# A change to a kernel

A Trainium2 kernel in Tile. Each change is traced through the code before it is run; then its result is given, and at the end why.

## The inputs

From the reference program:

~~~python
kernel_name = 'mk_sandwich_d1_jaxref_r4_2e9ffb'
_drawn_inputs = setup_inputs
def setup_inputs(seed: int=0):
    np.random.seed(seed)
    _w = jnp.asarray
    def _L0_attn_setup():
        import math
        import jax, jax.numpy as jnp
        import numpy as np
        N_HEADS = 16
        D_EMBED = 256
        key = jax.random.key(seed)
        ks = jax.random.split(key, 5)
        b, l, d = (2, 512, D_EMBED)
        return {'x': jax.random.normal(ks[0], (b, l, d), dtype=jnp.float32), 'w_in': jax.random.normal(ks[1], (3 * d, d), dtype=jnp.float32) * 0.02, 'b_in': jax.random.normal(ks[2], (3 * d,), dtype=jnp.float32) * 0.02, 'w_out': jax.random.normal(ks[3], (d, d), dtype=jnp.float32) * 0.02, 'b_out': jax.random.normal(ks[4], (d,), dtype=jnp.float32) * 0.02}
    _L0_attn_in = _L0_attn_setup()
    def _L0_ffn_setup():
        import jax, jax.numpy as jnp
        import numpy as np
        B, S, D, F, E, R = (4, 512, 256, 1024, 8, 4)
        key = jax.random.key(seed)
        ks = jax.random.split(key, 8)
        s_in = 1.0 / np.sqrt(D)
        s_ff = 1.0 / np.sqrt(F)
        return {'hidden_states': jax.random.normal(ks[0], (B, S, D), jnp.float32), 'gate_W': jax.random.normal(ks[1], (E, D), jnp.float32) * s_in, 'gate_b': jnp.zeros((E,), jnp.float32), 'wi_W': jax.random.normal(ks[2], (F, D), jnp.float32) * s_in, 'wi_b': jnp.zeros((F,), jnp.float32), 'wo_W': jax.random.normal(ks[3], (D, F), jnp.float32) * s_ff, 'wo_b': jnp.zeros((D,), jnp.float32), 'lora_A': jax.random.normal(ks[4], (E, R, D), jnp.float32) * s_in, 'lora_B': jax.random.normal(ks[5], (E, F, R), jnp.float32) * 0.02}
    _L0_ffn_in = _L0_ffn_setup()
    _d = {'L0_attn_x': _L0_attn_in['x'], 'L0_attn_w_in': _L0_attn_in['w_in'], 'L0_attn_b_in': _L0_attn_in['b_in'], 'L0_attn_w_out': _L0_attn_in['w_out'], 'L0_attn_b_out': _L0_attn_in['b_out'], 'L0_ffn_gate_W': _L0_ffn_in['gate_W'], 'L0_ffn_gate_b': _L0_ffn_in['gate_b'], 'L0_ffn_wi_W': _L0_ffn_in['wi_W'], 'L0_ffn_wi_b': _L0_ffn_in['wi_b'], 'L0_ffn_wo_W': _L0_ffn_in['wo_W'], 'L0_ffn_wo_b': _L0_ffn_in['wo_b'], 'L0_ffn_lora_A': _L0_ffn_in['lora_A'], 'L0_ffn_lora_B': _L0_ffn_in['lora_B']}
    _x0 = _d['L0_attn_x']
    _d['L0_attn_x'] = jax.random.normal(jax.random.fold_in(jax.random.key(seed), 1), (8, 512, 256), dtype=_x0.dtype)
    del _x0
    return _d
def setup_inputs(seed=0):
    import zlib
    import numpy as np
    out = dict(_drawn_inputs(seed))
    spreads = {'L0_ffn_gate_b': (0.0, 0.1), 'L0_ffn_wi_b': (0.0, 0.1), 'L0_ffn_wo_b': (0.0, 0.1)}
    factors = {}
    for name, (base, spread) in spreads.items():
        noise = np.random.default_rng([zlib.crc32(name.encode()), seed]).standard_normal(out[name].shape)
        drawn = base * np.exp(spread * noise) if base else spread * noise
        out[name] = jnp.asarray(drawn.astype(out[name].dtype))
    for name, factor in factors.items():
        out[name] = (out[name] * factor).astype(out[name].dtype)
    return out
~~~

## The kernel

This version passes the check below.

~~~python
from contextlib import ExitStack
import numpy as np
import concourse.bass as bass
import concourse.tile as tile
from concourse import mybir
from concourse._compat import with_exitstack
from concourse.masks import make_identity
F32 = mybir.dt.float32
AF = mybir.ActivationFunctionType
ALU = mybir.AluOpType
AX = mybir.AxisListType
P = 128
H = 16
HD = 16
NE = 8
R = 4
EPS = 1e-5
SCALE = 0.25
@with_exitstack
def kernel_body(
    ctx: ExitStack,
    tc: tile.TileContext,
    x: bass.AP,
    wqk: bass.AP,
    bqk: bass.AP,
    wv: bass.AP,
    bv: bass.AP,
    wout: bass.AP,
    bout: bass.AP,
    wga: bass.AP,
    gb: bass.AP,
    wi: bass.AP,
    wib: bass.AP,
    lb: bass.AP,
    wo: bass.AP,
    wob: bass.AP,
    out: bass.AP,
):
    nc = tc.nc
    B, L, D = x.shape
    NC = L // P
    ND = D // P
    NF = wi.shape[2] // P
    NG = H // 4
    const = ctx.enter_context(tc.tile_pool(name="const", bufs=1))
    io = ctx.enter_context(tc.tile_pool(name="io", bufs=3))
    work = ctx.enter_context(tc.tile_pool(name="work", bufs=2))
    small = ctx.enter_context(tc.tile_pool(name="small", bufs=3))
    ps_s = ctx.enter_context(tc.tile_pool(name="ps_s", bufs=3, space=bass.MemoryType.PSUM))
    ps_w = ctx.enter_context(tc.tile_pool(name="ps_w", bufs=2, space=bass.MemoryType.PSUM))
    xts = {}
    def load_x(b):
        xts[b] = io.tile([P, NC, D], F32, tag="xt", name=f"xt_{b}")
        nc.sync.dma_start(out=xts[b], in_=x[b].rearrange("(p c) d -> p c d", c=NC))
    load_x(0)
    def resident(name, src):
        t = const.tile(list(src.shape), F32, tag=name, name=name)
        nc.sync.dma_start(out=t, in_=src)
        return t
    def on_all_partitions(name, src):
        t = const.tile([P, src.shape[0]], F32, tag=name, name=name)
        nc.sync.dma_start(out=t, in_=src.partition_broadcast(P))
        return t
    wqk_sb = resident("wqk", wqk)
    bqk_sb = resident("bqk", bqk)
    wv_sb = resident("wv", wv)
    bv_sb = on_all_partitions("bv", bv)
    load_x(1)
    wout_sb = resident("wout", wout)
    bout_sb = on_all_partitions("bout", bout)
    wga_sb = resident("wga", wga)
    gb_sb = on_all_partitions("gb", gb)
    wi_sb = resident("wi", wi)
    wib_sb = resident("wib", wib)
    lb_sb = resident("lb", lb)
    wo_sb = resident("wo", wo)
    wob_sb = on_all_partitions("wob", wob)
    ident = const.tile([P, P], F32, tag="ident", name="ident")
    make_identity(nc, ident)
    mhalf = const.tile([P, NC], F32, tag="mhalf", name="mhalf")
    nc.gpsimd.memset(mhalf, -0.5)
    rank = const.tile([P, NE], F32, tag="rank", name="rank")
    for e in range(NE):
        nc.gpsimd.memset(rank[:, e : e + 1], float(NE - e))
    bq_sb = const.tile([P, NG], F32, tag="bq", name="bq")
    nc.vector.tensor_scalar_mul(bq_sb, bqk_sb[:, 0, :], SCALE)
    def over_tokens(v, n):
        return v.unsqueeze(1).to_broadcast([P, NC, n])
    def rstd_of(mv, name):
        rstd = small.tile([P, NC], F32, tag="rstd", name=name)
        nc.gpsimd.tensor_scalar(rstd, mv[:, :, 1], EPS, None, ALU.add)
        nc.gpsimd.tensor_tensor(rstd, rstd, mhalf, ALU.pow)
        return rstd
    def stats_of(src, c, st, mv):
        nc.vector.bn_stats(st[:, c, :], src[:, c, :])
        nc.vector.bn_aggr(mv[:, c, :], st[:, c, :])
    def others_first(n):
        for _ in range(n):
            yield
    def layernorm(src, name):
        st = small.tile([P, NC, nc.vector.BN_STATS_DIM], F32, tag="st", name=f"st_{name}")
        mv = small.tile([P, NC, nc.vector.BN_AGGR_DIM], F32, tag="mv", name=f"mv_{name}")
        for c in range(NC):
            stats_of(src, c, st, mv)
        yield
        rstd = rstd_of(mv, f"rstd_{name}")
        dst = work.tile([P, NC, D], F32, tag="ln", name=f"ln_{name}")
        for c in range(NC):
            nc.gpsimd.tensor_scalar(
                dst[:, c, :], src[:, c, :], mv[:, c, 0:1], rstd[:, c : c + 1],
                ALU.subtract, ALU.mult,
            )
        yield from others_first(4)
        return dst
    def transposed(src, name, tag):
        dst = work.tile([P, ND, L], F32, tag="T", name=f"{tag}_{name}")
        for dc in range(ND):
            ps = ps_w.tile([P, L], F32, tag="ps", name=f"pst_{tag}_{name}_{dc}")
            for c in range(NC):
                nc.tensor.transpose(
                    ps[:, c * P : (c + 1) * P], src[:, c, dc * P : (dc + 1) * P], ident
                )
            nc.vector.tensor_copy(dst[:, dc, :], ps)
            yield
        return dst
    def project(b, st):
        xn = yield from layernorm(xts[b], f"x_{b}")
        xnT = yield from transposed(xn, f"{b}", "xnT")
        qk = work.tile([P, 2, NG, L], F32, tag="qk", name=f"qk_{b}")
        for g in range(NG):
            for t in range(2):
                ps = ps_w.tile([P, L], F32, tag="ps", name=f"psqk_{b}_{g}_{t}")
                for dc in range(ND):
                    nc.tensor.matmul(
                        ps, wqk_sb[:, dc, t, g, :], xnT[:, dc, :],
                        start=(dc == 0), stop=(dc == ND - 1),
                    )
                nc.scalar.activation(
                    qk[:, t, g, :], ps, AF.Identity,
                    bias=(bq_sb[:, g : g + 1], bqk_sb[:, 1, g : g + 1])[t],
                    scale=(SCALE, 1.0)[t],
                )
                yield
        v = work.tile([P, NC, D], F32, tag="v", name=f"v_{b}")
        for c in range(NC):
            ps = ps_w.tile([P, L], F32, tag="ps", name=f"psv_{b}_{c}")
            for dc in range(ND):
                nc.tensor.matmul(
                    ps[:, :D], xnT[:, dc, c * P : (c + 1) * P], wv_sb[:, dc, :],
                    start=(dc == 0), stop=(dc == ND - 1),
                )
            nc.vector.tensor_add(v[:, c, :], ps[:, :D], bv_sb)
            yield
        st["qk"], st["v"] = qk, v
    def scores(b, st):
        qk = st["qk"]
        esum = work.tile([P, NC, H], F32, tag="esum", name=f"esum_{b}")
        for c in range(NC):
            for g in range(NG):
                for j in range(2):
                    sc = ps_s.tile([P, 2, L], F32, tag="sc", name=f"sc_{b}_{c}_{g}_{j}")
                    for i in range(2):
                        r0 = 32 * (2 * j + i)
                        nc.tensor.matmul(
                            sc[:, i, :],
                            qk[r0 : r0 + HD, 0, g, c * P : (c + 1) * P],
                            qk[r0 : r0 + HD, 1, g, :],
                            start=True, stop=True,
                        )
                    nmax = small.tile([P, 2], F32, tag="nmax", name=f"nmax_{b}_{c}_{g}_{j}")
                    nc.vector.tensor_reduce(nmax, sc, AX.X, ALU.max, negate=True)
                    for i in range(2):
                        h = 4 * g + 2 * j + i
                        nc.scalar.activation(
                            sc[:, i, :], sc[:, i, :], AF.Exp, bias=nmax[:, i : i + 1],
                            accum_out=esum[:, c, h : h + 1],
                        )
                    yield
        st["esum"] = esum
    def attend_and_feed(b, st):
        esum, v = st["esum"], st["v"]
        rden = small.tile([P, NC, H], F32, tag="rden", name=f"rden_{b}")
        nc.vector.reciprocal(rden, esum)
        asum = small.tile([P, NC, H], F32, tag="asum", name=f"asum_{b}")
        nc.vector.tensor_mul(asum, esum, rden)
        o = work.tile([P, NC, D], F32, tag="o", name=f"o_{b}")
        nc.gpsimd.tensor_tensor(
            o.rearrange("p c (h d) -> p (c h) d", d=HD),
            v.rearrange("p c (h d) -> p (c h) d", d=HD),
            asum.rearrange("p c h -> p (c h)").unsqueeze(2).to_broadcast([P, NC * H, HD]),
            ALU.mult,
        )
        yield from others_first(3)
        oT = yield from transposed(o, f"{b}", "oT")
        y = work.tile([P, NC, D], F32, tag="y", name=f"y_{b}")
        for c in range(NC):
            ps = ps_w.tile([P, L], F32, tag="ps", name=f"psy_{b}_{c}")
            for dc in range(ND):
                nc.tensor.matmul(
                    ps[:, :D], oT[:, dc, c * P : (c + 1) * P], wout_sb[:, dc, :],
                    start=(dc == 0), stop=(dc == ND - 1),
                )
            nc.vector.tensor_add(y[:, c, :], ps[:, :D], bout_sb)
            yield
        yn = yield from layernorm(y, f"y_{b}")
        x1 = work.tile([P, NC, D], F32, tag="x1", name=f"x1_{b}")
        nc.gpsimd.tensor_tensor(x1, xts.pop(b), yn, ALU.add)
        yield
        x2 = yield from layernorm(x1, f"x1_{b}")
        x2T = yield from transposed(x2, f"{b}", "x2T")
        psg = ps_w.tile([P, NC, NE + NE * R], F32, tag="ps", name=f"psg_{b}")
        for c in range(NC):
            for dc in range(ND):
                nc.tensor.matmul(
                    psg[:, c, :], x2T[:, dc, c * P : (c + 1) * P], wga_sb[:, dc, :],
                    start=(dc == 0), stop=(dc == ND - 1),
                )
        yield
        lg = small.tile([P, NC, NE], F32, tag="lg", name=f"lg_{b}")
        nc.vector.tensor_add(lg, psg[:, :, :NE], over_tokens(gb_sb, NE))
        best = small.tile([P, NC], F32, tag="best", name=f"best_{b}")
        nc.vector.tensor_reduce(best, lg, AX.X, ALU.max)
        nc.vector.tensor_tensor(
            lg, lg, best.unsqueeze(2).to_broadcast([P, NC, NE]), ALU.is_equal
        )
        nc.vector.tensor_mul(lg, lg, over_tokens(rank, NE))
        first = small.tile([P, NC], F32, tag="first", name=f"first_{b}")
        nc.vector.tensor_reduce(first, lg, AX.X, ALU.max)
        mask = small.tile([P, NC, NE], F32, tag="mask", name=f"mask_{b}")
        nc.vector.tensor_tensor(
            mask, lg, first.unsqueeze(2).to_broadcast([P, NC, NE]), ALU.is_equal
        )
        ax = small.tile([P, NC, NE * R], F32, tag="ax", name=f"ax_{b}")
        for c in range(NC):
            nc.vector.tensor_tensor(
                ax[:, c, :].rearrange("p (e r) -> p e r", r=R),
                psg[:, c, NE:].rearrange("p (e r) -> p e r", r=R),
                mask[:, c, :].unsqueeze(2).to_broadcast([P, NE, R]),
                ALU.mult,
            )
        yield from others_first(3)
        psa = ps_w.tile([P, L], F32, tag="ps", name=f"psa_{b}")
        for c in range(NC):
            nc.tensor.transpose(psa[: NE * R, c * P : (c + 1) * P], ax[:, c, :], ident)
        axT = work.tile([NE * R, L], F32, tag="axT", name=f"axT_{b}")
        nc.vector.tensor_copy(axT, psa[: NE * R, :])
        yield
        hT = work.tile([P, NF, L], F32, tag="hT", name=f"hT_{b}", bufs=1)
        for f in range(NF):
            ps = ps_w.tile([P, L], F32, tag="ps", name=f"psh_{b}_{f}")
            for dc in range(ND):
                nc.tensor.matmul(
                    ps, wi_sb[:, dc, f * P : (f + 1) * P], x2T[:, dc, :],
                    start=(dc == 0), stop=False,
                )
            nc.tensor.matmul(ps, lb_sb[:, f * P : (f + 1) * P], axT, start=False, stop=True)
            nc.scalar.activation(hT[:, f, :], ps, AF.Relu, bias=wib_sb[:, f : f + 1])
            yield
        z = work.tile([P, NC, D], F32, tag="z", name=f"z_{b}")
        for c in range(NC):
            ps = ps_w.tile([P, L], F32, tag="ps", name=f"psz_{b}_{c}")
            for f in range(NF):
                nc.tensor.matmul(
                    ps[:, :D], hT[:, f, c * P : (c + 1) * P], wo_sb[:, f, :],
                    start=(f == 0), stop=(f == NF - 1),
                )
            nc.vector.tensor_add(z[:, c, :], ps[:, :D], wob_sb)
            yield
        zn = yield from layernorm(z, f"z_{b}")
        res = io.tile([P, NC, D], F32, tag="res", name=f"res_{b}")
        nc.gpsimd.tensor_tensor(res, x1, zn, ALU.add)
        nc.sync.dma_start(out=out[b].rearrange("(p c) d -> p c d", c=NC), in_=res)
        yield
    state = [{} for _ in range(B)]
    for _ in project(0, state[0]):
        pass
    def beside(b):
        if b + 2 < B:
            load_x(b + 2)
        if b > 0:
            yield from attend_and_feed(b - 1, state[b - 1])
        if b + 1 < B:
            yield from project(b + 1, state[b + 1])
    for b in range(B):
        filler = beside(b)
        for _ in scores(b, state[b]):
            next(filler, None)
            next(filler, None)
        for _ in filler:
            pass
    for _ in attend_and_feed(B - 1, state[B - 1]):
        pass
def _k_major(w):
    n, k = w.shape
    return w.T.reshape(k // P, P, n).transpose(1, 0, 2)
def _laid_out(L0_attn_x, L0_attn_w_in, L0_attn_b_in, L0_attn_w_out, L0_attn_b_out,
              L0_ffn_gate_W, L0_ffn_gate_b, L0_ffn_wi_W, L0_ffn_wi_b, L0_ffn_wo_W, L0_ffn_wo_b,
              L0_ffn_lora_A, L0_ffn_lora_B):
    D = L0_attn_x.shape[-1]
    F = L0_ffn_wi_W.shape[0]
    w_in = L0_attn_w_in.reshape(H, 3, HD, D)
    b_in = L0_attn_b_in.reshape(H, 3, HD)
    wqk = np.zeros((2, H, 32, D), w_in.dtype)
    wqk[:, :, :HD] = w_in[:, :2].transpose(1, 0, 2, 3)
    bqk = np.zeros((2, H, 32), b_in.dtype)
    bqk[:, :, :HD] = b_in[:, :2].transpose(1, 0, 2)
    return {
        "x": L0_attn_x,
        "wqk": _k_major(wqk.reshape(-1, D)).reshape(P, D // P, 2, H // 4, P),
        "bqk": bqk.reshape(2, H // 4, P).transpose(2, 0, 1),
        "wv": _k_major(w_in[:, 2].reshape(-1, D)),
        "bv": b_in[:, 2].reshape(-1),
        "wout": _k_major(L0_attn_w_out),
        "bout": L0_attn_b_out,
        "wga": _k_major(np.concatenate([L0_ffn_gate_W, L0_ffn_lora_A.reshape(-1, D)])),
        "gb": L0_ffn_gate_b,
        "wi": _k_major(L0_ffn_wi_W),
        "wib": L0_ffn_wi_b.reshape(F // P, P).T,
        "lb": L0_ffn_lora_B.transpose(0, 2, 1).reshape(-1, F),
        "wo": _k_major(L0_ffn_wo_W),
        "wob": L0_ffn_wo_b,
    }
def kernel(**inputs):
    import concourse.bacc as bacc
    from concourse.bass_utils import run_bass_kernel_spmd
    nc = bacc.Bacc("TRN2", target_bir_lowering=False, num_devices=1)
    arrays, args = {}, []
    for name, a in _laid_out(**{k: np.asarray(v) for k, v in inputs.items()}).items():
        a = np.ascontiguousarray(a)
        arrays[f"in_{name}"] = a
        args.append(
            nc.dram_tensor(
                f"in_{name}", a.shape, mybir.dt.from_np(a.dtype), kind="ExternalInput"
            ).ap()
        )
    args.append(
        nc.dram_tensor("out", arrays["in_x"].shape, F32, kind="ExternalOutput").ap()
    )
    with tile.TileContext(nc) as tc:
        kernel_body(tc, *args)
    return run_bass_kernel_spmd(nc, [arrays], core_ids=[0]).results[0]["out"]
~~~

## The check

Each version is built for the chip and then run in the instruction-level simulator with its race detector on. The run must end, and the outputs must be finite and agree with the reference within bounds. A version can fail by a data race, a semaphore race, a deadlock, NaN or inf, wrong values, a read of memory that it has not written, or a refusal by the build. The simulator fills memory that was never written with NaN and refuses most reads of bytes that still belong to an earlier tile. Tile gives a tile its slot at its first write; tiles of one tag take their slots in the order in which the code first writes them, while other ready work may be reordered; a deadlock over slots is found when the kernel is built. The race detector takes semaphore waits and drains, with what follows from them, as order. Queue order serves between TensorE's matmuls and transposes, except in the row-tile case below; on another engine it does not order a compute instruction's write after an earlier compute instruction's read, whatever the distance. It also counts as data races, when nothing orders them, two engines on one PSUM bank and 32-partition quadrant, reads included; two matmuls from different row tiles of one tiling mode into one bank and quadrant; and two Pool instructions in which different Q7 cores both read or both write the same 16 partitions, the cores being counted from each operand's start partition. A wait on an engine's compute instruction covers its earlier compute instructions. Most reads of SBUF or PSUM bytes last written under another tensor's name are refused, padding included.

## Change 1, to the kernel above

~~~diff
--- before.py
+++ after.py
@@ -6,6 +6,7 @@
 from concourse._compat import with_exitstack
 from concourse.masks import make_identity
 F32 = mybir.dt.float32
+F32R = mybir.dt.float32r
 AF = mybir.ActivationFunctionType
 ALU = mybir.AluOpType
 AX = mybir.AxisListType
@@ -30,8 +31,8 @@
     wga: bass.AP,
     gb: bass.AP,
     wi: bass.AP,
-    wib: bass.AP,
     lb: bass.AP,
+    low: bass.AP,
     wo: bass.AP,
     wob: bass.AP,
     out: bass.AP,
@@ -40,41 +41,65 @@
     B, L, D = x.shape
     NC = L // P
     ND = D // P
-    NF = wi.shape[2] // P
-    NG = H // 4
+    F = wi.shape[2]
+    NF = F // P
+    NG = 2
+    NP = 4
+    GA = NE + NE * R
+    KL = lb.shape[0]
+    ER = NE * R
     const = ctx.enter_context(tc.tile_pool(name="const", bufs=1))
     io = ctx.enter_context(tc.tile_pool(name="io", bufs=3))
     work = ctx.enter_context(tc.tile_pool(name="work", bufs=2))
     small = ctx.enter_context(tc.tile_pool(name="small", bufs=3))
     ps_s = ctx.enter_context(tc.tile_pool(name="ps_s", bufs=3, space=bass.MemoryType.PSUM))
     ps_w = ctx.enter_context(tc.tile_pool(name="ps_w", bufs=2, space=bass.MemoryType.PSUM))
+    def f32(t):
+        return t.bitcast(F32)
     xts = {}
     def load_x(b):
         xts[b] = io.tile([P, NC, D], F32, tag="xt", name=f"xt_{b}")
         nc.sync.dma_start(out=xts[b], in_=x[b].rearrange("(p c) d -> p c d", c=NC))
-    load_x(0)
-    def resident(name, src):
-        t = const.tile(list(src.shape), F32, tag=name, name=name)
-        nc.sync.dma_start(out=t, in_=src)
-        return t
+    def split(hi, lo, src, eng):
+        if eng is nc.gpsimd:
+            eng.tensor_scalar(hi, src, 1.0, 0.0, ALU.mult, ALU.add)
+        else:
+            eng.tensor_copy(hi, src)
+        eng.tensor_tensor(lo, src, f32(hi), ALU.subtract)
+    def flat(t):
+        n = len(t.shape) - 1
+        if n == 1:
+            return t
+        names = "abcdef"[:n]
+        return t.rearrange(f"p {' '.join(names)} -> p ({' '.join(names)})")
+    def weight(name, src, eng, scale=None):
+        hi = const.tile(list(src.shape), F32R, tag=f"{name}h", name=f"{name}h")
+        lo = const.tile(list(src.shape), F32R, tag=f"{name}l", name=f"{name}l")
+        fs, fh, fl = flat(src), flat(hi), flat(lo)
+        n = fs.shape[1]
+        for i in range(0, n, 1024):
+            m = min(1024, n - i)
+            t = work.tile([P, 1024], F32, tag="tok", name=f"{name}_{i}")
+            nc.sync.dma_start(out=t[:, :m], in_=fs[:, i : i + m])
+            split(fh[:, i : i + m], fl[:, i : i + m], t[:, :m], eng)
+        return hi, lo
     def on_all_partitions(name, src):
         t = const.tile([P, src.shape[0]], F32, tag=name, name=name)
         nc.sync.dma_start(out=t, in_=src.partition_broadcast(P))
         return t
-    wqk_sb = resident("wqk", wqk)
-    bqk_sb = resident("bqk", bqk)
-    wv_sb = resident("wv", wv)
-    bv_sb = on_all_partitions("bv", bv)
-    load_x(1)
-    wout_sb = resident("wout", wout)
-    bout_sb = on_all_partitions("bout", bout)
-    wga_sb = resident("wga", wga)
-    gb_sb = on_all_partitions("gb", gb)
-    wi_sb = resident("wi", wi)
-    wib_sb = resident("wib", wib)
-    lb_sb = resident("lb", lb)
-    wo_sb = resident("wo", wo)
-    wob_sb = on_all_partitions("wob", wob)
+    load_x(0)
+    wqk_h = const.tile([P, ND, 2, NG, P], F32R, tag="wqkh", name="wqkh")
+    wqk_l = const.tile([P, ND, 2, NG, P], F32R, tag="wqkl", name="wqkl")
+    wqk_f = work.tile([P, ND, 2, NG, P], F32, tag="tok", name="wqk_f")
+    for dc in range(ND):
+        nc.sync.dma_start(out=wqk_f[:, dc], in_=wqk[:, dc])
+    bqk_sb = const.tile([P, 2, NG], F32, tag="bqk", name="bqk")
+    nc.sync.dma_start(out=bqk_sb, in_=bqk)
+    for dc in range(ND):
+        q_f, k_f = flat(wqk_f[:, dc, 0]), flat(wqk_f[:, dc, 1])
+        nc.vector.tensor_scalar(q_f, q_f, SCALE, None, ALU.mult)
+        split(flat(wqk_h[:, dc]), flat(wqk_l[:, dc]), flat(wqk_f[:, dc]), nc.vector)
+    nc.vector.tensor_scalar(bqk_sb[:, 0], bqk_sb[:, 0], SCALE, None, ALU.mult)
     ident = const.tile([P, P], F32, tag="ident", name="ident")
     make_identity(nc, ident)
     mhalf = const.tile([P, NC], F32, tag="mhalf", name="mhalf")
@@ -82,217 +107,376 @@
     rank = const.tile([P, NE], F32, tag="rank", name="rank")
     for e in range(NE):
         nc.gpsimd.memset(rank[:, e : e + 1], float(NE - e))
-    bq_sb = const.tile([P, NG], F32, tag="bq", name="bq")
-    nc.vector.tensor_scalar_mul(bq_sb, bqk_sb[:, 0, :], SCALE)
-    def over_tokens(v, n):
-        return v.unsqueeze(1).to_broadcast([P, NC, n])
-    def rstd_of(mv, name):
-        rstd = small.tile([P, NC], F32, tag="rstd", name=name)
-        nc.gpsimd.tensor_scalar(rstd, mv[:, :, 1], EPS, None, ALU.add)
-        nc.gpsimd.tensor_tensor(rstd, rstd, mhalf, ALU.pow)
-        return rstd
-    def stats_of(src, c, st, mv):
-        nc.vector.bn_stats(st[:, c, :], src[:, c, :])
-        nc.vector.bn_aggr(mv[:, c, :], st[:, c, :])
-    def others_first(n):
-        for _ in range(n):
-            yield
-    def layernorm(src, name):
+    wv_h, wv_l = weight("wv", wv, nc.gpsimd)
+    bv_sb = on_all_partitions("bv", bv)
+    load_x(1)
+    late = {}
+    def late_weights():
+        late["wout"] = weight("wout", wout, nc.gpsimd)
+        late["bout"] = on_all_partitions("bout", bout)
+        yield
+        t = work.tile([P, ND, GA], F32, tag="tok", name="wga_f")
+        nc.sync.dma_start(out=t, in_=wga)
+        wga_hl = const.tile([P, ND, 2, GA], F32R, tag="wga", name="wga")
+        nc.vector.tensor_copy(wga_hl[:, :, 0], t)
+        nc.vector.tensor_tensor(wga_hl[:, :, 1], t, f32(wga_hl[:, :, 0]), ALU.subtract)
+        late["wga"] = wga_hl
+        late["gb"] = on_all_partitions("gb", gb)
+        yield
+        t = work.tile([P, F], F32, tag="tok", name="lb_f")
+        nc.sync.dma_start(out=t[:KL], in_=lb)
+        low_sb = const.tile([P, 1], F32, tag="low", name="low")
+        nc.sync.dma_start(out=low_sb[:KL], in_=low)
+        lbs = const.tile([P, F], F32R, tag="lbs", name="lbs")
+        hi = work.tile([P, F], F32R, tag="ln", name="lb_h")
+        nc.vector.tensor_copy(hi[:KL], t[:KL])
+        nc.vector.scalar_tensor_tensor(
+            lbs[:KL], f32(hi[:KL]), low_sb[:KL], t[:KL], ALU.mult, ALU.add
+        )
+        late["lbs"] = lbs
+        yield
+        late["wi"] = weight("wi", wi, nc.gpsimd)
+        yield
+        late["wo"] = weight("wo", wo, nc.gpsimd)
+        late["wob"] = on_all_partitions("wob", wob)
+        yield
+    axs_sb = []
+    for i in range(2):
+        t = const.tile([P, L], F32R, tag=f"axs{i}", name=f"axs{i}")
+        nc.vector.memset(f32(t[3 * ER : 4 * ER]), 1.0)
+        axs_sb.append(t)
+    def split_ps(hi, lo, ps, how, bias=None, relu=False):
+        n = ps.shape[1]
+        func = AF.Relu if relu else AF.Identity
+        kw = {} if bias is None else {"bias": bias}
+        if how == "A":
+            nc.scalar.activation(hi, ps, func, **kw)
+            if relu:
+                nc.vector.scalar_tensor_tensor(lo, ps, 0.0, f32(hi), ALU.max, ALU.subtract)
+            elif bias is None:
+                nc.vector.tensor_tensor(lo, ps, f32(hi), ALU.subtract)
+            else:
+                nc.vector.scalar_tensor_tensor(lo, ps, bias, f32(hi), ALU.add, ALU.subtract)
+        else:
+            full = work.tile([P, L], F32, tag="full", name="full", bufs=4)
+            nc.scalar.activation(full[:, :n], ps, func, **kw)
+            nc.gpsimd.tensor_scalar(hi, full[:, :n], 1.0, 0.0, ALU.mult, ALU.add)
+            nc.gpsimd.tensor_tensor(lo, full[:, :n], f32(hi), ALU.subtract)
+    def layernorm(src, cs, name, tag="ln"):
+        n = len(cs)
         st = small.tile([P, NC, nc.vector.BN_STATS_DIM], F32, tag="st", name=f"st_{name}")
         mv = small.tile([P, NC, nc.vector.BN_AGGR_DIM], F32, tag="mv", name=f"mv_{name}")
-        for c in range(NC):
-            stats_of(src, c, st, mv)
-        yield
-        rstd = rstd_of(mv, f"rstd_{name}")
-        dst = work.tile([P, NC, D], F32, tag="ln", name=f"ln_{name}")
-        for c in range(NC):
+        for i, c in enumerate(cs):
+            nc.vector.bn_stats(st[:, i, :], src[:, c, :])
+            nc.vector.bn_aggr(mv[:, i, :], st[:, i, :])
+        yield
+        nr = small.tile([P, 2, NC], F32, tag="nr", name=f"nr_{name}")
+        nc.gpsimd.tensor_scalar(nr[:, 1, :n], mv[:, :n, 1], 1.0, EPS, ALU.mult, ALU.add)
+        nc.gpsimd.tensor_tensor(nr[:, 1, :n], nr[:, 1, :n], mhalf[:, :n], ALU.pow)
+        nc.gpsimd.tensor_scalar(nr[:, 0, :n], mv[:, :n, 0], -1.0, 0.0, ALU.mult, ALU.add)
+        dst = work.tile([P, NC, D], F32, tag=tag, name=f"ln_{name}")
+        for i, c in enumerate(cs):
             nc.gpsimd.tensor_scalar(
-                dst[:, c, :], src[:, c, :], mv[:, c, 0:1], rstd[:, c : c + 1],
-                ALU.subtract, ALU.mult,
-            )
-        yield from others_first(4)
+                dst[:, c, :], src[:, c, :], nr[:, 0, i : i + 1], nr[:, 1, i : i + 1],
+                ALU.add, ALU.mult,
+            )
+        yield
         return dst
-    def transposed(src, name, tag):
-        dst = work.tile([P, ND, L], F32, tag="T", name=f"{tag}_{name}")
+    def transposed(src, cs, dc, name):
+        ps = ps_w.tile([P, L], F32, tag="ps", name=f"pst_{name}_{dc}")
+        for i, c in enumerate(cs):
+            nc.tensor.transpose(
+                ps[:, i * P : (i + 1) * P], src[:, c, dc * P : (dc + 1) * P], ident
+            )
+        return ps[:, : len(cs) * P]
+    def three(ps, wh, wl, xh, xl, start=True, stop=True):
+        terms = [
+            (w, xx)
+            for k in range(len(wh))
+            for w, xx in ((wh[k], xh[k]), (wh[k], xl[k]), (wl[k], xh[k]))
+        ]
+        for i, (w, xx) in enumerate(terms):
+            nc.tensor.matmul(
+                ps, w, xx, start=start and i == 0, stop=stop and i == len(terms) - 1
+            )
+    state = [{} for _ in range(B)]
+    def project(b):
+        st = state[b]
+        allc = list(range(NC))
+        xn = yield from layernorm(xts[b], allc, f"x_{b}")
+        xh = work.tile([P, ND, L], F32R, tag="xnh", name=f"xnh_{b}", bufs=1)
+        xl = work.tile([P, ND, L], F32R, tag="xnl", name=f"xnl_{b}", bufs=1)
         for dc in range(ND):
-            ps = ps_w.tile([P, L], F32, tag="ps", name=f"pst_{tag}_{name}_{dc}")
-            for c in range(NC):
-                nc.tensor.transpose(
-                    ps[:, c * P : (c + 1) * P], src[:, c, dc * P : (dc + 1) * P], ident
-                )
-            nc.vector.tensor_copy(dst[:, dc, :], ps)
+            ps = transposed(xn, allc, dc, f"xn_{b}")
+            split_ps(xh[:, dc, :], xl[:, dc, :], ps, HOW["xn"])
             yield
-        return dst
-    def project(b, st):
-        xn = yield from layernorm(xts[b], f"x_{b}")
-        xnT = yield from transposed(xn, f"{b}", "xnT")
-        qk = work.tile([P, 2, NG, L], F32, tag="qk", name=f"qk_{b}")
+        xhs = [xh[:, dc, :] for dc in range(ND)]
+        xls = [xl[:, dc, :] for dc in range(ND)]
         for g in range(NG):
             for t in range(2):
                 ps = ps_w.tile([P, L], F32, tag="ps", name=f"psqk_{b}_{g}_{t}")
-                for dc in range(ND):
-                    nc.tensor.matmul(
-                        ps, wqk_sb[:, dc, t, g, :], xnT[:, dc, :],
-                        start=(dc == 0), stop=(dc == ND - 1),
-                    )
-                nc.scalar.activation(
-                    qk[:, t, g, :], ps, AF.Identity,
-                    bias=(bq_sb[:, g : g + 1], bqk_sb[:, 1, g : g + 1])[t],
-                    scale=(SCALE, 1.0)[t],
-                )
+                three(
+                    ps,
+                    [wqk_h[:, dc, t, g, :] for dc in range(ND)],
+                    [wqk_l[:, dc, t, g, :] for dc in range(ND)],
+                    xhs, xls,
+                )
+                hl = work.tile([P, 2, L], F32R, tag="hl", name=f"hl_{b}_{g}_{t}")
+                split_ps(
+                    hl[:, 0, :], hl[:, 1, :], ps, HOW["qk"], bias=bqk_sb[:, t, g : g + 1]
+                )
+                rows = work.tile([P, NP, L], F32R, tag="rows", name=f"rows_{b}_{g}_{t}", bufs=4)
+                for u in range(4):
+                    part = (u // 2, u % 2)[t]
+                    for e in range(2):
+                        r0 = 64 * e + HD * u
+                        nc.sync.dma_start(
+                            out=f32(rows[r0 : r0 + HD, :, :]),
+                            in_=f32(hl[64 * e : 64 * e + 64, part, :]).rearrange(
+                                "(j r) n -> r j n", r=HD
+                            ),
+                        )
+                st["qk"[t], g] = rows
                 yield
         v = work.tile([P, NC, D], F32, tag="v", name=f"v_{b}")
-        for c in range(NC):
-            ps = ps_w.tile([P, L], F32, tag="ps", name=f"psv_{b}_{c}")
-            for dc in range(ND):
-                nc.tensor.matmul(
-                    ps[:, :D], xnT[:, dc, c * P : (c + 1) * P], wv_sb[:, dc, :],
-                    start=(dc == 0), stop=(dc == ND - 1),
-                )
-            nc.vector.tensor_add(v[:, c, :], ps[:, :D], bv_sb)
-            yield
-        st["qk"], st["v"] = qk, v
-    def scores(b, st):
-        qk = st["qk"]
-        esum = work.tile([P, NC, H], F32, tag="esum", name=f"esum_{b}")
-        for c in range(NC):
-            for g in range(NG):
-                for j in range(2):
-                    sc = ps_s.tile([P, 2, L], F32, tag="sc", name=f"sc_{b}_{c}_{g}_{j}")
-                    for i in range(2):
-                        r0 = 32 * (2 * j + i)
-                        nc.tensor.matmul(
-                            sc[:, i, :],
-                            qk[r0 : r0 + HD, 0, g, c * P : (c + 1) * P],
-                            qk[r0 : r0 + HD, 1, g, :],
-                            start=True, stop=True,
-                        )
-                    nmax = small.tile([P, 2], F32, tag="nmax", name=f"nmax_{b}_{c}_{g}_{j}")
-                    nc.vector.tensor_reduce(nmax, sc, AX.X, ALU.max, negate=True)
-                    for i in range(2):
-                        h = 4 * g + 2 * j + i
-                        nc.scalar.activation(
-                            sc[:, i, :], sc[:, i, :], AF.Exp, bias=nmax[:, i : i + 1],
-                            accum_out=esum[:, c, h : h + 1],
-                        )
-                    yield
-        st["esum"] = esum
-    def attend_and_feed(b, st):
-        esum, v = st["esum"], st["v"]
-        rden = small.tile([P, NC, H], F32, tag="rden", name=f"rden_{b}")
-        nc.vector.reciprocal(rden, esum)
-        asum = small.tile([P, NC, H], F32, tag="asum", name=f"asum_{b}")
-        nc.vector.tensor_mul(asum, esum, rden)
-        o = work.tile([P, NC, D], F32, tag="o", name=f"o_{b}")
+        for c2 in range(NC // 2):
+            ps = ps_w.tile([P, 2, D], F32, tag="ps", name=f"psv_{b}_{c2}")
+            for i in range(2):
+                cols = slice((2 * c2 + i) * P, (2 * c2 + i + 1) * P)
+                three(
+                    ps[:, i, :],
+                    [a[:, cols] for a in xhs], [a[:, cols] for a in xls],
+                    [wv_h[:, dc, :] for dc in range(ND)], [wv_l[:, dc, :] for dc in range(ND)],
+                )
+                yield
+            nc.vector.tensor_tensor(
+                v[:, 2 * c2 : 2 * c2 + 2, :], ps,
+                bv_sb.unsqueeze(1).to_broadcast([P, 2, D]), ALU.add,
+            )
+        st["v"] = v
+    def scores(b, order):
+        st = state[b]
+        esum = st["esum"] = work.tile([P, NC, H], F32, tag="esum", name=f"esum_{b}")
+        for g, c in order:
+            q, k = st["q", g], st["k", g]
+            for j in range(NP):
+                sc = ps_s.tile([P, 2, L], F32, tag="sc", name=f"sc_{b}_{g}_{c}_{j}")
+                for e in range(2):
+                    r0 = 64 * e
+                    nc.tensor.matmul(
+                        sc[:, e, :],
+                        q[r0 : r0 + 64, j, c * P : (c + 1) * P],
+                        k[r0 : r0 + 64, j, :],
+                        start=True, stop=True,
+                    )
+                nmax = small.tile([P, 2], F32, tag="nmax", name=f"nmax_{b}_{g}_{c}_{j}", bufs=6)
+                nc.vector.tensor_reduce(nmax, sc, AX.X, ALU.max, negate=True)
+                for e in range(2):
+                    h = 8 * g + 2 * j + e
+                    nc.scalar.activation(
+                        sc[:, e, :], sc[:, e, :], AF.Exp, bias=nmax[:, e : e + 1],
+                        accum_out=esum[:, c, h : h + 1],
+                    )
+                yield
+    def attend_and_feed(b, cs):
+        st = state[b]
+        n = len(cs)
+        c0, c1 = cs[0], cs[-1] + 1
+        name = f"{b}_{c0}"
+        esum, v = st["esum"][:, c0:c1, :], st["v"][:, c0:c1, :]
+        asum = small.tile([P, NC, H], F32, tag="asum", name=f"asum_{name}")[:, :n, :]
+        nc.vector.reciprocal(asum, esum)
+        nc.vector.tensor_mul(asum, esum, asum)
+        o = work.tile([P, NC, D], F32, tag="tok", name=f"o_{name}")[:, :n, :]
         nc.gpsimd.tensor_tensor(
             o.rearrange("p c (h d) -> p (c h) d", d=HD),
             v.rearrange("p c (h d) -> p (c h) d", d=HD),
-            asum.rearrange("p c h -> p (c h)").unsqueeze(2).to_broadcast([P, NC * H, HD]),
+            asum.rearrange("p c h -> p (c h)").unsqueeze(2).to_broadcast([P, n * H, HD]),
             ALU.mult,
         )
-        yield from others_first(3)
-        oT = yield from transposed(o, f"{b}", "oT")
-        y = work.tile([P, NC, D], F32, tag="y", name=f"y_{b}")
-        for c in range(NC):
-            ps = ps_w.tile([P, L], F32, tag="ps", name=f"psy_{b}_{c}")
+        yield
+        oh = work.tile([P, ND, L], F32R, tag="oh", name=f"oh_{name}", bufs=1)
+        ol = work.tile([P, ND, L], F32R, tag="ol", name=f"ol_{name}", bufs=1)
+        rel = list(range(n))
+        for dc in range(ND):
+            ps = transposed(o, rel, dc, f"o_{name}")
+            split_ps(oh[:, dc, : n * P], ol[:, dc, : n * P], ps, HOW["o"])
+            yield
+        wout_h, wout_l = late["wout"]
+        y = work.tile([P, NC, D], F32, tag="tok", name=f"y_{name}")
+        for c2 in range(n // 2):
+            ps = ps_w.tile([P, 2, D], F32, tag="ps", name=f"psy_{name}_{c2}")
+            for i in range(2):
+                cols = slice((2 * c2 + i) * P, (2 * c2 + i + 1) * P)
+                three(
+                    ps[:, i, :],
+                    [oh[:, dc, cols] for dc in range(ND)],
+                    [ol[:, dc, cols] for dc in range(ND)],
+                    [wout_h[:, dc, :] for dc in range(ND)],
+                    [wout_l[:, dc, :] for dc in range(ND)],
+                )
+                yield
+            nc.vector.tensor_tensor(
+                y[:, 2 * c2 : 2 * c2 + 2, :], ps,
+                late["bout"].unsqueeze(1).to_broadcast([P, 2, D]), ALU.add,
+            )
+        yn = yield from layernorm(y, rel, f"y_{name}")
+        x1 = work.tile([P, NC, D], F32, tag="x1", name=f"x1_{name}")
+        nc.gpsimd.tensor_tensor(x1[:, :n], xts[b][:, c0:c1], yn[:, :n], ALU.add)
+        yield
+        x2 = yield from layernorm(x1, rel, f"x1_{name}")
+        xh = work.tile([P, ND, L], F32R, tag="x2h", name=f"x2h_{name}", bufs=1)
+        xl = work.tile([P, ND, L], F32R, tag="x2l", name=f"x2l_{name}", bufs=1)
+        for dc in range(ND):
+            ps = transposed(x2, rel, dc, f"x2_{name}")
+            split_ps(xh[:, dc, : n * P], xl[:, dc, : n * P], ps, HOW["x2"])
+            yield
+        wga_hl = late["wga"]
+        psg = ps_w.tile([P, NC, 2, GA], F32, tag="ps", name=f"psg_{name}")
+        for c in range(n):
+            cols = slice(c * P, (c + 1) * P)
             for dc in range(ND):
                 nc.tensor.matmul(
-                    ps[:, :D], oT[:, dc, c * P : (c + 1) * P], wout_sb[:, dc, :],
-                    start=(dc == 0), stop=(dc == ND - 1),
-                )
-            nc.vector.tensor_add(y[:, c, :], ps[:, :D], bout_sb)
-            yield
-        yn = yield from layernorm(y, f"y_{b}")
-        x1 = work.tile([P, NC, D], F32, tag="x1", name=f"x1_{b}")
-        nc.gpsimd.tensor_tensor(x1, xts.pop(b), yn, ALU.add)
-        yield
-        x2 = yield from layernorm(x1, f"x1_{b}")
-        x2T = yield from transposed(x2, f"{b}", "x2T")
-        psg = ps_w.tile([P, NC, NE + NE * R], F32, tag="ps", name=f"psg_{b}")
-        for c in range(NC):
-            for dc in range(ND):
+                    psg[:, c], xh[:, dc, cols], wga_hl[:, dc], start=(dc == 0), stop=False
+                )
                 nc.tensor.matmul(
-                    psg[:, c, :], x2T[:, dc, c * P : (c + 1) * P], wga_sb[:, dc, :],
-                    start=(dc == 0), stop=(dc == ND - 1),
-                )
-        yield
-        lg = small.tile([P, NC, NE], F32, tag="lg", name=f"lg_{b}")
-        nc.vector.tensor_add(lg, psg[:, :, :NE], over_tokens(gb_sb, NE))
-        best = small.tile([P, NC], F32, tag="best", name=f"best_{b}")
+                    psg[:, c, 0], xl[:, dc, cols], wga_hl[:, dc, 0],
+                    start=False, stop=(dc == ND - 1),
+                )
+        yield
+        ga = small.tile([P, NC, GA], F32, tag="ga", name=f"ga_{name}")[:, :n]
+        nc.vector.tensor_reduce(ga, psg[:, :n].rearrange("p c t m -> p c m t"), AX.X, ALU.add)
+        lg = small.tile([P, NC, NE], F32, tag="lg", name=f"lg_{name}")[:, :n]
+        nc.vector.tensor_add(
+            lg, ga[:, :, :NE], late["gb"].unsqueeze(1).to_broadcast([P, n, NE])
+        )
+        best = small.tile([P, NC], F32, tag="best", name=f"best_{name}")[:, :n]
         nc.vector.tensor_reduce(best, lg, AX.X, ALU.max)
         nc.vector.tensor_tensor(
-            lg, lg, best.unsqueeze(2).to_broadcast([P, NC, NE]), ALU.is_equal
-        )
-        nc.vector.tensor_mul(lg, lg, over_tokens(rank, NE))
-        first = small.tile([P, NC], F32, tag="first", name=f"first_{b}")
+            lg, lg, best.unsqueeze(2).to_broadcast([P, n, NE]), ALU.is_equal
+        )
+        nc.vector.tensor_mul(lg, lg, rank.unsqueeze(1).to_broadcast([P, n, NE]))
+        first = small.tile([P, NC], F32, tag="first", name=f"first_{name}")[:, :n]
         nc.vector.tensor_reduce(first, lg, AX.X, ALU.max)
-        mask = small.tile([P, NC, NE], F32, tag="mask", name=f"mask_{b}")
         nc.vector.tensor_tensor(
-            mask, lg, first.unsqueeze(2).to_broadcast([P, NC, NE]), ALU.is_equal
-        )
-        ax = small.tile([P, NC, NE * R], F32, tag="ax", name=f"ax_{b}")
-        for c in range(NC):
+            lg, lg, first.unsqueeze(2).to_broadcast([P, n, NE]), ALU.is_equal
+        )
+        ax = small.tile([P, NC, ER], F32, tag="ax", name=f"ax_{name}")[:, :n]
+        nc.vector.tensor_tensor(
+            ax.rearrange("p c (e r) -> p c e r", r=R),
+            ga[:, :, NE:].rearrange("p c (e r) -> p c e r", r=R),
+            lg.unsqueeze(3).to_broadcast([P, n, NE, R]),
+            ALU.mult,
+        )
+        ax3 = small.tile([P, NC, 3, ER], F32R, tag="ax3", name=f"ax3_{name}", bufs=2)[:, :n]
+        nc.vector.tensor_copy(ax3[:, :, 0], ax)
+        nc.vector.tensor_copy(ax3[:, :, 1], ax)
+        nc.vector.tensor_tensor(ax3[:, :, 2], ax, f32(ax3[:, :, 0]), ALU.subtract)
+        yield
+        psa = ps_w.tile([P, L], F32, tag="ps", name=f"psa_{name}")
+        for c in range(n):
+            nc.tensor.transpose(
+                psa[: 3 * ER, c * P : (c + 1) * P],
+                f32(ax3[:, c]).rearrange("p t m -> p (t m)"), ident,
+            )
+        axs = axs_sb[b % 2]
+        nc.scalar.activation(axs[: 3 * ER, : n * P], psa[: 3 * ER, : n * P], AF.Copy)
+        yield
+        (wi_h, wi_l), (wo_h, wo_l), lbs = late["wi"], late["wo"], late["lbs"]
+        z = work.tile([P, NC, D], F32, tag="tok", name=f"z_{name}")
+        for half in range(n // 2):
+            toks = slice(half * 2 * P, (half + 1) * 2 * P)
+            hh, hl = [], []
+            for f2 in range(NF // 2):
+                ps = ps_w.tile([P, 2, 2 * P], F32, tag="ps", name=f"psh_{name}_{half}_{f2}")
+                for i in range(2):
+                    fs = slice((2 * f2 + i) * P, (2 * f2 + i + 1) * P)
+                    three(
+                        ps[:, i, :],
+                        [wi_h[:, dc, fs] for dc in range(ND)],
+                        [wi_l[:, dc, fs] for dc in range(ND)],
+                        [xh[:, dc, toks] for dc in range(ND)],
+                        [xl[:, dc, toks] for dc in range(ND)],
+                        stop=False,
+                    )
+                    nc.tensor.matmul(
+                        ps[:, i, :], lbs[:KL, fs], axs[:KL, toks], start=False, stop=True
+                    )
+                    yield
+                a = work.tile([P, 2, 2 * P], F32R, tag="hTh", name=f"hTh_{name}_{half}_{f2}", bufs=5)
+                c = work.tile([P, 2, 2 * P], F32R, tag="hTl", name=f"hTl_{name}_{half}_{f2}", bufs=5)
+                split_ps(
+                    a.rearrange("p i t -> p (i t)"), c.rearrange("p i t -> p (i t)"),
+                    ps.rearrange("p i t -> p (i t)"), HOW["h"], relu=True,
+                )
+                for i in range(2):
+                    hh.append(a[:, i])
+                    hl.append(c[:, i])
+            yield
+            ps = ps_w.tile([P, 2, D], F32, tag="ps", name=f"psz_{name}_{half}")
+            for i in range(2):
+                cols = slice(i * P, (i + 1) * P)
+                for f0 in range(0, NF, 2):
+                    three(
+                        ps[:, i, :],
+                        [hh[f][:, cols] for f in range(f0, f0 + 2)],
+                        [hl[f][:, cols] for f in range(f0, f0 + 2)],
+                        [wo_h[:, f, :] for f in range(f0, f0 + 2)],
+                        [wo_l[:, f, :] for f in range(f0, f0 + 2)],
+                        start=(f0 == 0), stop=(f0 == NF - 2),
+                    )
+                    yield
             nc.vector.tensor_tensor(
-                ax[:, c, :].rearrange("p (e r) -> p e r", r=R),
-                psg[:, c, NE:].rearrange("p (e r) -> p e r", r=R),
-                mask[:, c, :].unsqueeze(2).to_broadcast([P, NE, R]),
-                ALU.mult,
-            )
-        yield from others_first(3)
-        psa = ps_w.tile([P, L], F32, tag="ps", name=f"psa_{b}")
-        for c in range(NC):
-            nc.tensor.transpose(psa[: NE * R, c * P : (c + 1) * P], ax[:, c, :], ident)
-        axT = work.tile([NE * R, L], F32, tag="axT", name=f"axT_{b}")
-        nc.vector.tensor_copy(axT, psa[: NE * R, :])
-        yield
-        hT = work.tile([P, NF, L], F32, tag="hT", name=f"hT_{b}", bufs=1)
-        for f in range(NF):
-            ps = ps_w.tile([P, L], F32, tag="ps", name=f"psh_{b}_{f}")
-            for dc in range(ND):
-                nc.tensor.matmul(
-                    ps, wi_sb[:, dc, f * P : (f + 1) * P], x2T[:, dc, :],
-                    start=(dc == 0), stop=False,
-                )
-            nc.tensor.matmul(ps, lb_sb[:, f * P : (f + 1) * P], axT, start=False, stop=True)
-            nc.scalar.activation(hT[:, f, :], ps, AF.Relu, bias=wib_sb[:, f : f + 1])
-            yield
-        z = work.tile([P, NC, D], F32, tag="z", name=f"z_{b}")
-        for c in range(NC):
-            ps = ps_w.tile([P, L], F32, tag="ps", name=f"psz_{b}_{c}")
-            for f in range(NF):
-                nc.tensor.matmul(
-                    ps[:, :D], hT[:, f, c * P : (c + 1) * P], wo_sb[:, f, :],
-                    start=(f == 0), stop=(f == NF - 1),
-                )
-            nc.vector.tensor_add(z[:, c, :], ps[:, :D], wob_sb)
-            yield
-        zn = yield from layernorm(z, f"z_{b}")
-        res = io.tile([P, NC, D], F32, tag="res", name=f"res_{b}")
-        nc.gpsimd.tensor_tensor(res, x1, zn, ALU.add)
-        nc.sync.dma_start(out=out[b].rearrange("(p c) d -> p c d", c=NC), in_=res)
-        yield
-    state = [{} for _ in range(B)]
-    for _ in project(0, state[0]):
+                z[:, 2 * half : 2 * half + 2, :], ps,
+                late["wob"].unsqueeze(1).to_broadcast([P, 2, D]), ALU.add,
+            )
+        zn = yield from layernorm(z, rel, f"z_{name}")
+        res = work.tile([P, NC, D], F32, tag="res", name=f"res_{name}", bufs=1)
+        nc.gpsimd.tensor_tensor(res[:, :n], x1[:, :n], zn[:, :n], ALU.add)
+        nc.sync.dma_start(
+            out=out[b].rearrange("(p c) d -> p c d", c=NC)[:, c0:c1], in_=res[:, :n]
+        )
+        yield
+    for _ in project(0):
         pass
     def beside(b):
         if b + 2 < B:
             load_x(b + 2)
+        if b == 0:
+            yield from late_weights()
+        if b + 1 < B:
+            yield from project(b + 1)
         if b > 0:
-            yield from attend_and_feed(b - 1, state[b - 1])
-        if b + 1 < B:
-            yield from project(b + 1, state[b + 1])
+            yield from attend_and_feed(b - 1, list(range(NC)))
+    def run(steps, filler, ratio):
+        owed = 0.0
+        for _ in steps:
+            owed += ratio
+            while owed >= 1:
+                owed -= 1
+                next(filler, None)
     for b in range(B):
         filler = beside(b)
-        for _ in scores(b, state[b]):
-            next(filler, None)
-            next(filler, None)
+        if b < B - 1:
+            run(scores(b, [(g, c) for g in range(NG) for c in range(NC)]), filler, RATIO)
+        else:
+            run(scores(b, [(g, c) for g in range(NG) for c in range(2)]), filler, 2 * RATIO)
+            for _ in filler:
+                pass
+            filler = attend_and_feed(b, [0, 1])
+            run(scores(b, [(g, c) for g in range(NG) for c in range(2, 4)]), filler, RATIO)
         for _ in filler:
             pass
-    for _ in attend_and_feed(B - 1, state[B - 1]):
+    for _ in attend_and_feed(B - 1, [2, 3]):
         pass
+HOW = {"xn": "A", "qk": "B", "o": "B", "x2": "A", "h": "B"}
+RATIO = 2.0
 def _k_major(w):
     n, k = w.shape
     return w.T.reshape(k // P, P, n).transpose(1, 0, 2)
+def _by_pairs(w):
+    w = w.reshape(2, 4, 2, HD, *w.shape[2:])
+    return w.swapaxes(1, 2).reshape(2, P, *w.shape[4:])
 def _laid_out(L0_attn_x, L0_attn_w_in, L0_attn_b_in, L0_attn_w_out, L0_attn_b_out,
               L0_ffn_gate_W, L0_ffn_gate_b, L0_ffn_wi_W, L0_ffn_wi_b, L0_ffn_wo_W, L0_ffn_wo_b,
               L0_ffn_lora_A, L0_ffn_lora_B):
@@ -300,14 +484,16 @@
     F = L0_ffn_wi_W.shape[0]
     w_in = L0_attn_w_in.reshape(H, 3, HD, D)
     b_in = L0_attn_b_in.reshape(H, 3, HD)
-    wqk = np.zeros((2, H, 32, D), w_in.dtype)
-    wqk[:, :, :HD] = w_in[:, :2].transpose(1, 0, 2, 3)
-    bqk = np.zeros((2, H, 32), b_in.dtype)
-    bqk[:, :, :HD] = b_in[:, :2].transpose(1, 0, 2)
+    wqk = np.stack([_by_pairs(w_in[:, t]) for t in range(2)])
+    bqk = np.stack([_by_pairs(b_in[:, t]) for t in range(2)])
+    lb = L0_ffn_lora_B.transpose(0, 2, 1).reshape(-1, F)
+    low = np.zeros((3 * NE * R + 2, 1), np.float32)
+    low[NE * R : 2 * NE * R] = -1
+    low[-1] = -1
     return {
         "x": L0_attn_x,
-        "wqk": _k_major(wqk.reshape(-1, D)).reshape(P, D // P, 2, H // 4, P),
-        "bqk": bqk.reshape(2, H // 4, P).transpose(2, 0, 1),
+        "wqk": _k_major(wqk.reshape(-1, D)).reshape(P, D // P, 2, 2, P),
+        "bqk": bqk.transpose(2, 0, 1),
         "wv": _k_major(w_in[:, 2].reshape(-1, D)),
         "bv": b_in[:, 2].reshape(-1),
         "wout": _k_major(L0_attn_w_out),
@@ -315,8 +501,8 @@
         "wga": _k_major(np.concatenate([L0_ffn_gate_W, L0_ffn_lora_A.reshape(-1, D)])),
         "gb": L0_ffn_gate_b,
         "wi": _k_major(L0_ffn_wi_W),
-        "wib": L0_ffn_wi_b.reshape(F // P, P).T,
-        "lb": L0_ffn_lora_B.transpose(0, 2, 1).reshape(-1, F),
+        "lb": np.concatenate([lb, lb, lb, L0_ffn_wi_b[None], L0_ffn_wi_b[None]]),
+        "low": low,
         "wo": _k_major(L0_ffn_wo_W),
         "wob": L0_ffn_wo_b,
     }
~~~

### Trace

**Step 1. The diff by hunk.**
- F32R is added. `wib` is dropped from the arguments and `low` added. `NG` becomes 2, `NP` is 4, `GA` is 40, `KL` is 98.
- Weights become hi/lo F32R pairs staged through tag "tok", and several arrive in `late_weights`.
- `axs0`/`axs1` are constants, and `split_ps` uses tag "full" (4 buffers).
- `layernorm`, `transposed` and `project` are rewritten and `three` is added, with tags "xnh", "xnl", "hl" and "rows" (4 buffers).
- `scores` takes an order and contracts 64 rows at partitions 0 and 64.
- `attend_and_feed` takes a list of chunks. Tags "oh", "ol", "x2h", "x2l", "hTh" and "hTl" are new, and "res" moves to `work`.
- The driver splits the last batch in two. The host layout pairs heads.

**Step 2. PSUM.** `ps_s` holds 3 tiles of [128, 2, 512] fp32, two banks each: 6. `ps_w` holds 2 of one bank. That makes 8 of 8. `psg` is 4·2·40·4 = 1280 bytes, within one bank. `psh` is 2·256·4 = 2048 bytes, exactly one bank.

**Step 3. SBUF space, in bytes per partition.** Do the hi/lo pairs and the four "rows" buffers fit?
- `const`: wqk 8192; bqk, mhalf, rank, gb and low at 32 each, 160; ident 512; wv 4096; bv 1024; wout 4096; bout 1024; wga 640; lbs 4096; wi 16384; wo 16384; wob 1024; axs 4096. Sum 61728.
- `io`: xt 3·4096 = 12288.
- `work`: tok 8192, ln 8192, full 8192, xnh+xnl 8192, hl 8192, rows 4·8192 = 32768, v 8192, esum 512, oh+ol 8192, x1 8192, x2h+x2l 8192, hTh 10240, hTl 10240, res 4096. Sum 131584.
- `small`: st 288 (six statistics assumed), mv 96, nr 96, nmax 192, asum 768, ga 1920, lg 384, best 96, first 96, ax 1536, ax3 3072. Sum 8544.

The total is 61728 + 12288 + 131584 + 8544 = 214144. The Trainium skill's SBUF page gives 224 KiB less 16 KiB of descriptor scratch, about 208 KiB, which is 212992. The excess is 1152 bytes. Removing all 32-byte rounding saves only a few hundred bytes. Every pool is entered on the one ExitStack and stays open to the end, so nothing is shared between pools. On the stated limit the allocation does not fit.

**Step 4. Weights.** For `wi`, `flat` gives 2048 columns, loaded in two pieces of 1024, and `split` covers both. `wqk_f` is loaded for dc 0 and 1 before scaling. `lbs` is formed as `hi*low + t`: rows 32 to 63 have low −1 and give t−hi, and row 97 likewise gives the bias remainder. `axs` rows 96 to 127 are set to 1.0 and rows 0 to 95 come from `psa`, so `axs[:KL]` with KL 98 is written. These close.

**Step 5. The "rows" DMA.** The source is `hl[64 * e : 64 * e + 64, part, :]` rearranged `"(j r) n -> r j n"`. For e=0 the leading dimension is r, 16 partitions. The second, j, has 4 entries stepping 16 partitions. The Trainium skill's DMA page warns that such an SBUF-side pattern builds and runs but mis-addresses, because later steps are applied inside the partition's row. On that rule j=1 leaves `hl` and reads unrelated bytes. Whether the simulator models this is not visible in the code, so the fault is possible here.

The destination steps r in dim 0 and j along the row, which is legal. Rows 0 to 63 are filled by u=0..3 for e=0 and rows 64 to 127 for e=1, so the contraction reads nothing unwritten on the destination side. Query parts are hi, hi, lo, lo and key parts hi, lo, hi, lo, which gives the full product.

**Step 6. Slots.** Rows of batch b+1, g=0 need the slots of batch b, g=0. Those are released by 16 score steps that use only `sc`, `nmax` and `esum`, none of which waits on `rows`. `v` of b+1 needs `v` of b−1, read by the `o` multiply in `attend_and_feed(b-1)`, which is written later in the code. That multiply takes "tok", not "ps", so it can go ahead. `hTh` keeps 4 tiles alive per half out of 5. No cycle appears.

**Step 7. The last batch, b=7.** `scores` begins with `esum = st["esum"] = work.tile(...)`. The first call, chunks 0 and 1, creates one tile and writes its chunks 0 and 1.

Then `filler = attend_and_feed(b, [0, 1])` makes a generator whose body has not started. `run` starts the second `scores`, which replaces `st["esum"]` with a new tile before its first yield. Only after that does `next(filler, None)` run the body, taking `st["esum"][:, 0:2, :]` from the new tile.

The second call writes only chunks 2 and 3 of that tile. So `nc.vector.reciprocal(asum, esum)` reads 128 bytes per partition that no instruction wrote under this tile. The slot previously held an earlier `esum`. This is a certain bad read, if the program is built.

**Step 8. Remaining places.** Score matmuls for e=0 and e=1 come from row tiles 0 and 64, and `sc[:, 0]` and `sc[:, 1]` are separate banks, so they do not meet. In `psg`, the first matmul of each c writes 80 columns with start, and earlier chunks are already complete; clearing bits leaves their data. GpSimd in `split_ps` reads `full` in SBUF, never PSUM. VectorE forms such as `tensor_tensor(lo, ps, f32(hi))` have one PSUM input. These close. Whether the builder accepts F32R operands written through `f32(rows)` cannot be told from the printed lines.

**Step 9. Weighing.** Three faults stand: the space total of 214144 against about 212992, the unwritten `esum` of the last batch, and the doubtful partition step in the `rows` DMA. The space fault is met while building, before any instruction runs. The `esum` read is certain if the build succeeds. The forecast is a refusal for lack of SBUF, with the read of unwritten or earlier-tile data as the close alternative.

Verdict before the run: the build refuses it (chance of passing: 3 in 100).

### Result

The version was refused by the build.

~~~text
ValueError: Not enough space for pool "small" with 8.34375 kb per partition, max_allocated=0 in MemoryType.SB. There was 7.0625 kb per partition left
  Pool allocated at kernel.py:54
  line 526, in kernel: kernel_body(tc, *args)
~~~

## Trying a fix

Step 3 found it: 8.34375 kb is its 8544 bytes for `small`, against 7.0625 kb (7232) left, 1312 short. One 2048-byte `full` buffer covers that without dropping live data. The hidden faults of steps 5 and 7, `rows` source and replaced `esum`, are mended too.

~~~diff
--- before.py
+++ after.py
@@ -159,5 +159,5 @@
                 nc.vector.scalar_tensor_tensor(lo, ps, bias, f32(hi), ALU.add, ALU.subtract)
         else:
-            full = work.tile([P, L], F32, tag="full", name="full", bufs=4)
+            full = work.tile([P, L], F32, tag="full", name="full", bufs=3)
             nc.scalar.activation(full[:, :n], ps, func, **kw)
             nc.gpsimd.tensor_scalar(hi, full[:, :n], 1.0, 0.0, ALU.mult, ALU.add)
@@ -231,10 +231,10 @@
                     for e in range(2):
                         r0 = 64 * e + HD * u
-                        nc.sync.dma_start(
-                            out=f32(rows[r0 : r0 + HD, :, :]),
-                            in_=f32(hl[64 * e : 64 * e + 64, part, :]).rearrange(
-                                "(j r) n -> r j n", r=HD
-                            ),
-                        )
+                        for j in range(NP):
+                            s0 = 64 * e + HD * j
+                            nc.sync.dma_start(
+                                out=f32(rows[r0 : r0 + HD, j, :]),
+                                in_=f32(hl[s0 : s0 + HD, part, :]),
+                            )
                 st["qk"[t], g] = rows
                 yield
@@ -257,5 +257,7 @@
     def scores(b, order):
         st = state[b]
-        esum = st["esum"] = work.tile([P, NC, H], F32, tag="esum", name=f"esum_{b}")
+        if "esum" not in st:
+            st["esum"] = work.tile([P, NC, H], F32, tag="esum", name=f"esum_{b}")
+        esum = st["esum"]
         for g, c in order:
             q, k = st["q", g], st["k", g]
~~~

Freeing 2048 bytes leaves 736 after `small`. Three `full` tiles should not deadlock: each is read by the two Pool operations right after its write, and the score steps, whose end frees the `rows` slots those operations can wait behind, use no `full` tile. Both last-batch `scores` calls now fill one `esum`, and each `rows` DMA keeps 16 partitions in dim 0. The cost is four times as many of these DMAs. The untested F32R forms, their accuracy and the slot order across interleaved generators remain the main risk. Chance of passing: 72 in 100.

The patched version passed the check.

The build now accepts the pools and the run passes, in the simulator only, not on a chip. The patch cures the shortage by requesting 2048 bytes less, and gives up the overlap of a fourth `full` buffer. A fifth `hTh` or `hTl` buffer was another place, since four are alive per half. No run tested the `rows` and `esum` hunks alone, so neither is proven necessary.

## Why change 1 failed

All pools are entered on one `ExitStack`, so their requests add up until the end, and a pool is refused when the partition has less left than it asks for. The message gives that rule, and the Trainium skill's SBUF page gives about 208 KiB usable. Before the change each weight was held once in F32, and the `full`, `rows` and `ax3` buffers did not exist.

On a chip. The build refuses this version, so no program exists and nothing reaches a chip.

The trace in hindsight. The forecast was right, and Step 3 decided it.

One number is off. Step 3, "The excess is 1152 bytes": it is 1312. The listed pools before `small`, 205600, plus the space left give 212832, 160 below its limit of 212992; where those 160 go is not printed. The assumption "six statistics assumed" is consistent with the exact 8544, but five would round up to the same 96 bytes per buffer.

Step 7's second fault, a fresh `esum` tile made by the second `scores` call of the last batch, holds in the code. The patched version lacks it through `if "esum" not in st`. Step 5's partition-stepping `"(j r) n -> r j n"` source is also gone there. The refused build reached neither, and the passing run does not show how either would have ended. It does show that the F32R forms in Step 8's doubt are accepted.

To carry over. When a change adds hi/lo copies and more buffers, add up every tag times its buffers over all open pools in bytes, and leave margin below the roughly 208 KiB figure, since here 160 bytes less were available.
